# A change to a kernel

A Trainium2 kernel in Tile. Each change is traced through the code before it is run; then its result is given, and at the end why.

## The inputs

From the reference program:

~~~python
kernel_name = 'mk_adj_preln_d2_adj_512_1dd73d'
~~~

The reference program's inputs, by name, type and shape:

~~~text
x: float32 [128, 128, 512]
adj: float32 [128, 128, 128]
L0_gnn_W: float32 [8, 512, 64]
L0_gnn_b: float32 [8, 64]
L0_gnn_a_self: float32 [8, 64]
L0_gnn_a_neigh: float32 [8, 64]
L1_gnn_W1: float32 [1024, 512]
L1_gnn_b1: float32 [1024]
L1_gnn_gamma: float32 [1024]
L1_gnn_beta: float32 [1024]
L1_gnn_W2: float32 [512, 1024]
L1_gnn_b2: float32 [512]
~~~

## The kernel

This version passes the check below.

~~~python
from contextlib import ExitStack
import concourse.bass as bass
import concourse.tile as tile
from concourse import mybir
from concourse.masks import make_identity
from concourse._compat import with_exitstack
F32 = mybir.dt.float32
AF = mybir.ActivationFunctionType
ALU = mybir.AluOpType
AX = mybir.AxisListType
P = 128
B = 32
NB = P // B
EPS = 1e-5
NEG_BIG = 1e10
SLOPE = 0.2
TINY = 1e-37
G = 2
STEP = 22.4
class Order:
    def __init__(self):
        self.todo = []
    def at(self, place, fn, *args):
        self.todo.append((place, len(self.todo), fn, args))
    def issue(self):
        for _, _, fn, args in sorted(self.todo, key=lambda t: t[:2]):
            fn(*args)
@with_exitstack
def gat_then_hypergraph_kernel(
    ctx: ExitStack,
    tc: tile.TileContext,
    x: bass.AP,
    adj: bass.AP,
    w0: bass.AP,
    b0: bass.AP,
    a_self: bass.AP,
    a_neigh: bass.AP,
    w1t: bass.AP,
    b1: bass.AP,
    gamma: bass.AP,
    beta: bass.AP,
    w2t: bass.AP,
    b2: bass.AP,
    out: bass.AP,
):
    nc = tc.nc
    N, C, F = x.shape
    H, _, U = w0.shape
    DH = w1t.shape[1]
    KF = F // P
    KH = DH // P
    HB = H // 2
    FB = HB * U
    QH = H // 4
    E = 2 * HB
    U1 = U + 1
    const = ctx.enter_context(tc.tile_pool(name="const", bufs=1))
    io = ctx.enter_context(tc.tile_pool(name="io", bufs=8))
    wk = ctx.enter_context(tc.tile_pool(name="wk", bufs=2))
    dr = ctx.enter_context(tc.tile_pool(name="dr", bufs=2, space=bass.MemoryType.DRAM))
    gp = ctx.enter_context(tc.tile_pool(name="gp", bufs=2))
    sm = ctx.enter_context(tc.tile_pool(name="sm", bufs=4))
    ps = ctx.enter_context(tc.tile_pool(name="ps", bufs=4, space=bass.MemoryType.PSUM))
    pa = ctx.enter_context(tc.tile_pool(name="pa", bufs=1, space=bass.MemoryType.PSUM))
    ctx.enter_context(tc.manual_schedule())
    def psum(name):
        return ps.tile([P, 512], F32, tag="ps", name=name)
    def psum4(name):
        return pa.tile([P, 4, 512], F32, tag="pa", name=name)
    ident = const.tile([P, P], F32, name="ident")
    make_identity(nc, ident)
    neghalf = const.tile([P, 1], F32, name="neghalf")
    nc.gpsimd.memset(neghalf, -0.5)
    S = [dict() for _ in range(N)]
    SP = [dict() for _ in range(N // G)]
    def load_x(n):
        S[n]["xt"] = io.tile([P, F], F32, tag="xt", name=f"xt_{n}")
        nc.sync.dma_start(S[n]["xt"], x[n])
    def load_adj(g):
        s = SP[g]
        s["at"] = gp.tile([P, G, P], F32, tag="at", name=f"at_{g}")
        nc.sync.dma_start(s["at"], adj[g * G : (g + 1) * G].rearrange("n c e -> c n e"))
        s["w"] = gp.tile([P, G, P], F32, tag="w", name=f"w_{g}")
        nc.sync.dma_start(s["w"], adj[g * G : (g + 1) * G, 0, :].partition_broadcast(P))
    load_x(0)
    load_adj(0)
    w0_sb = const.tile([P, KF, 2, FB + E], F32, name="w0_sb")
    w1_sb = const.tile([P, KF, DH], F32, name="w1_sb")
    w2_sb = const.tile([P, KH, F], F32, name="w2_sb")
    a_bc = []
    for s, a in enumerate((a_self, a_neigh)):
        t = wk.tile([P, H, U], F32, tag="h1", name=f"a_bc_{s}")
        nc.gpsimd.dma_start(
            t.rearrange("p h u -> p (h u)"),
            a.rearrange("h u -> (h u)").partition_broadcast(P),
        )
        a_bc.append(t)
    for k in range(KF):
        for b in range(2):
            nc.sync.dma_start(
                w0_sb[:, k, b, 0:FB].rearrange("p (h u) -> p h u", h=HB),
                w0[b * HB : (b + 1) * HB, k * P : (k + 1) * P, :].rearrange(
                    "h p u -> p h u"
                ),
            )
    load_x(1)
    b0_bc = const.tile([P, F], F32, name="b0_bc")
    nc.gpsimd.dma_start(b0_bc, b0.rearrange("h u -> (h u)").partition_broadcast(P))
    b1_bc = const.tile([P, DH], F32, name="b1_bc")
    nc.gpsimd.dma_start(b1_bc, b1.partition_broadcast(P))
    b2_bc = const.tile([P, F], F32, name="b2_bc")
    nc.gpsimd.dma_start(b2_bc, b2.partition_broadcast(P))
    gam = const.tile([P, KH], F32, name="gam")
    bet = const.tile([P, KH], F32, name="bet")
    def load_more():
        nc.sync.dma_start(w1_sb, w1t.rearrange("(k p) h -> p k h", p=P))
        nc.sync.dma_start(bet, beta.rearrange("(k p) -> p k", p=P))
        nc.sync.dma_start(gam, gamma.rearrange("(k p) -> p k", p=P))
        nc.sync.dma_start(w2_sb, w2t.rearrange("(k p) o -> p k o", p=P))
    bw_bc = const.tile([P, F], F32, name="bw_bc")
    def score_weights():
        for s in range(2):
            for k in range(KF):
                for b in range(2):
                    prod = wk.tile([P, HB, U], F32, tag="v", name=f"prod_{s}_{k}_{b}")
                    nc.vector.tensor_tensor(
                        prod,
                        w0_sb[:, k, b, 0:FB].rearrange("p (h u) -> p h u", h=HB),
                        a_bc[s][:, b * HB : (b + 1) * HB, :],
                        ALU.mult,
                    )
                    nc.vector.tensor_reduce(
                        w0_sb[:, k, b, FB + s * HB : FB + (s + 1) * HB],
                        prod,
                        AX.X,
                        ALU.add,
                    )
    EW = P + QH
    pads = []
    for i in range(2):
        pad = const.tile([P, 2 * EW], F32, name=f"pad_{i}")
        nc.vector.memset(pad, 0.0)
        nc.vector.memset(
            pad[:, 0:P].rearrange("p (q y) -> p q y", y=32)[:, :, QH : 2 * QH], 1.0
        )
        nc.vector.memset(
            pad[:, P : 2 * P].rearrange("p (q y) -> p q y", y=32)[:, :, 0:QH], 1.0
        )
        pads.append(pad)
    dh = const.tile([P, QH], F32, name="dh")
    iq = ident.rearrange("p (q y) -> p q y", y=32)
    for j in range(QH):
        nc.vector.tensor_reduce(
            dh[:, j : j + 1], iq[:, :, j : 2 * QH : QH], AX.XY, ALU.add
        )
    diag = const.tile([P, QH, P], F32, name="diag")
    nc.vector.tensor_copy(diag, dh.unsqueeze(2).to_broadcast([P, QH, P]))
    NF = 3
    feats = []
    for i in range(NF):
        t = const.tile([P, H, U1], F32, name=f"feats_{i}")
        nc.gpsimd.memset(t[:, :, U : U + 1], 1.0)
        feats.append(t)
    def second_weights():
        bw_ps = psum("bw_ps")
        for k in range(KH):
            nc.tensor.matmul(
                bw_ps,
                bet[:, k : k + 1].to_broadcast([P, P]),
                w2_sb[:, k],
                start=(k == 0),
                stop=(k == KH - 1),
            )
        nc.vector.tensor_copy(bw_bc, bw_ps)
        for k in range(KH):
            nc.vector.tensor_scalar(
                w2_sb[:, k], w2_sb[:, k], gam[:, k : k + 1], None, ALU.mult
            )
        mean_w = const.tile([P, P], F32, name="mean_w")
        nc.vector.memset(mean_w, 1.0 / DH)
        cm_ps = psum("cm_ps")
        for k in range(KH):
            nc.tensor.matmul(
                cm_ps, mean_w, w2_sb[:, k], start=(k == 0), stop=(k == KH - 1)
            )
        for k in range(KH):
            nc.vector.tensor_tensor(w2_sb[:, k], w2_sb[:, k], cm_ps, ALU.subtract)
    def norm_stats(n, key, pieces):
        st = sm.tile([P, len(pieces), 6], F32, tag="st", name=f"st_{key}{n}")
        for j, piece in enumerate(pieces):
            nc.vector.bn_stats(st[:, j, :], piece)
        S[n]["st" + key] = st
    def norm_rstd(n, key):
        mv = sm.tile([P, 2], F32, tag="mv", name=f"mv_{key}{n}")
        nc.vector.bn_aggr(mv, S[n].pop("st" + key))
        ve = sm.tile([P, 1], F32, tag="ve", name=f"ve_{key}{n}")
        nc.gpsimd.tensor_scalar(ve, mv[:, 1:2], EPS, None, ALU.add)
        rstd = sm.tile([P, 1], F32, tag="rstd" + key, name=f"rstd_{key}{n}")
        nc.gpsimd.tensor_tensor(rstd, ve, neghalf, ALU.pow)
        S[n]["mv" + key], S[n]["rstd" + key] = mv, rstd
    def norm_relu(n, key, out, xt):
        mv, rstd = S[n].pop("mv" + key), S[n].pop("rstd" + key)
        nmr = sm.tile([P, 1], F32, tag="nmr" + key, name=f"nmr_{key}{n}")
        nc.gpsimd.tensor_scalar(nmr, mv[:, 0:1], -1.0, rstd, ALU.mult, ALU.mult)
        nc.scalar.activation(out, xt, AF.Relu, bias=nmr, scale=rstd)
    def send(n, key, rows, k):
        d = dr.tile([P, NB, k * B], F32, tag=key + "d", name=f"{key}d_{n}")
        S[n][key + "d"] = d
        nc.sync.dma_start(d, rows.rearrange("p b k y -> p b (k y)"))
    def fetch(n, key, k):
        d = S[n].pop(key + "d")
        m = wk.tile([P, NB, k * B], F32, tag=key + "m", name=f"{key}m_{n}")
        S[n][key + "m"] = m
        for b in range(NB):
            nc.sync.dma_start(
                m[b * B : (b + 1) * B], d[:, b, :].rearrange("(a x) r -> x a r", x=B)
            )
    def turn(n, key, k, tag):
        S[n][tag] = wk.tile([P, k, P], F32, tag=tag, name=f"{tag}_{n}")
        nc.vector.transpose(
            S[n][tag].rearrange("p k (a x) -> p k a x", x=B),
            S[n].pop(key + "m").rearrange("p a (k y) -> p k a y", y=B),
        )
    def adj_masks(g):
        s = SP[g]
        s["neg"] = gp.tile([P, G, P], F32, tag="neg", name=f"neg_{g}")
        nc.gpsimd.tensor_scalar(s["neg"], s["at"], 1.0, NEG_BIG, ALU.subtract, ALU.mult)
        s["hm"] = gp.tile([P, G, P], F32, tag="hm", name=f"hm_{g}")
        nc.vector.tensor_scalar(s["hm"], s["at"], 0.0, None, ALU.not_equal)
        hw = gp.tile([P, G, P], F32, tag="hw", name=f"hw_{g}")
        nc.vector.tensor_tensor(hw, s["hm"], s.pop("w"), ALU.mult)
        deg = sm.tile([P, G], F32, tag="deg", name=f"deg_{g}")
        nc.vector.tensor_reduce(deg, hw, AX.X, ALU.add)
        pos = sm.tile([P, G], F32, tag="pos", name=f"pos_{g}")
        nc.vector.tensor_scalar(pos, deg, 0.0, None, ALU.is_gt)
        nc.vector.tensor_scalar(deg, deg, TINY, None, ALU.max)
        nc.vector.reciprocal(deg, deg)
        s["dn"] = gp.tile([P, G], F32, tag="dn", name=f"dn_{g}", bufs=4)
        nc.vector.tensor_tensor(s["dn"], deg, pos, ALU.mult)
    def adj_turn(g):
        s = SP[g]
        s["a_ps"] = psum(f"a_{g}")
        hm = s.pop("hm")
        for i in range(G):
            nc.tensor.transpose(s["a_ps"][:, i * P : (i + 1) * P], hm[:, i, :], ident)
    def adj_weigh(g):
        s = SP[g]
        a_v = s.pop("a_ps")[:, : G * P].rearrange("p (g c) -> p g c", g=G)
        s["hmT"] = gp.tile([P, G, P], F32, tag="hmT", name=f"hmT_{g}")
        nc.scalar.copy(s["hmT"], a_v)
        be = sm.tile([P, G], F32, tag="be", name=f"be_{g}")
        nc.vector.tensor_reduce(be, s["hmT"], AX.X, ALU.add)
        nc.vector.tensor_scalar(be, be, 1.0, None, ALU.max)
        nc.vector.reciprocal(be, be)
        s["hmb"] = gp.tile([P, G, P], F32, tag="hmb", name=f"hmb_{g}")
        for i in range(G):
            nc.vector.tensor_scalar(
                s["hmb"][:, i, :], s["hmT"][:, i, :], be[:, i : i + 1], None, ALU.mult
            )
    def adj_square(g):
        s = SP[g]
        s["k_ps"] = psum(f"k_{g}")
        hmT, hmb = s.pop("hmT"), s.pop("hmb")
        for i in range(G):
            nc.tensor.matmul(
                s["k_ps"][:, i * P : (i + 1) * P],
                hmT[:, i, :],
                hmb[:, i, :],
                start=True,
                stop=True,
            )
    def adj_keep(g):
        s = SP[g]
        s["kk"] = gp.tile([P, G, P], F32, tag="kk", name=f"kk_{g}", bufs=4)
        nc.scalar.copy(
            s["kk"].rearrange("p g c -> p (g c)"), s.pop("k_ps")[:, : G * P]
        )
    def relu_x(n):
        s = S[n]
        s["xn"] = wk.tile([P, NB, KF, B], F32, tag="xn", name=f"xn_{n}")
        norm_relu(
            n,
            "a",
            s["xn"].rearrange("p b k y -> p k b y"),
            s["xt"].rearrange("p (k b y) -> p k b y", k=KF, y=B),
        )
    def features(n):
        s = S[n]
        s["f"] = psum4(f"f_{n}")
        hT = s.pop("hT")
        for k in range(KF):
            for b in range(2):
                nc.tensor.matmul(
                    s["f"][:, b, 0 : FB + E],
                    hT[:, k, :],
                    w0_sb[:, k, b, :],
                    start=(k == 0),
                    stop=(k == KF - 1),
                )
    def keep_features(n):
        s = S[n]
        f = s.pop("f")
        pad = pads[n % 2]
        for t in range(2):
            nc.vector.tensor_copy(
                pad[:, t * EW : t * EW + P]
                .rearrange("p (b q y) -> p b q y", b=2, y=32)[:, :, :, 0:QH],
                f[:, 0:2, FB + t * HB : FB + (t + 1) * HB].rearrange(
                    "p b (q j) -> p b q j", j=QH
                ),
            )
        nc.vector.tensor_tensor(
            feats[n % NF].rearrange("p (b h) u -> p b h u", b=2)[:, :, :, 0:U],
            f[:, 0:2, 0:FB].rearrange("p b (h u) -> p b h u", u=U),
            b0_bc.rearrange("p (b h u) -> p b h u", b=2, u=U),
            ALU.add,
        )
    def turn_e(n):
        s = S[n]
        s["eT"] = psum(f"eT_{n}")
        pad = pads[n % 2]
        for t in range(2):
            nc.tensor.transpose(
                s["eT"][:, t * P : (t + 1) * P], pad[:, t * P : (t + 1) * P], ident
            )
    def keep_e(n):
        s = S[n]
        eT = s.pop("eT")
        s["lt"] = wk.tile([P, P], F32, tag="lt", name=f"lt_{n}")
        nc.scalar.copy(s["lt"], eT[:, 0:P])
        s["rt"] = wk.tile([P, QH, P], F32, tag="rt", name=f"rt_{n}")
        nc.vector.tensor_tensor(
            s["rt"], diag, eT[:, P : 2 * P].unsqueeze(1).to_broadcast([P, QH, P]), ALU.mult
        )
    def scores(n):
        s = S[n]
        s["d"] = psum4(f"d_{n}")
        lt, rt = s.pop("lt"), s.pop("rt")
        for q in range(4):
            rows = slice(32 * q, 32 * q + 2 * QH)
            nc.tensor.matmul(
                s["d"][:, q, 0 : QH * P],
                lt[rows, :],
                rt[rows].rearrange("k h j -> k (h j)"),
                start=True,
                stop=True,
            )
    def leaky(n):
        s = S[n]
        d = s.pop("d")[:, :, 0 : QH * P]
        s["sc"] = wk.tile([P, H, P], F32, tag="sc", name=f"sc_{n}")
        part = s["sc"].rearrange("p (q h) j -> p q (h j)", q=4)
        nc.scalar.mul(part, d, SLOPE)
        s["dp"] = d, part
    def leaky_max(n):
        d, part = S[n].pop("dp")
        nc.vector.tensor_tensor(part, d, part, ALU.max)
    def mask(n):
        s = S[n]
        neg = SP[n // G]["neg"][:, n % G : n % G + 1, :]
        nc.gpsimd.tensor_tensor(s["sc"], s["sc"], neg.to_broadcast([P, H, P]), ALU.add)
    def row_max(n):
        s = S[n]
        s["nmx"] = sm.tile([P, H], F32, tag="nmx", name=f"nmx_{n}")
        nc.vector.tensor_reduce(s["nmx"], s["sc"], AX.X, ALU.max, negate=True)
    def exps(n):
        s = S[n]
        nmx, sc = s.pop("nmx"), s.pop("sc")
        s["pp"] = wk.tile([P, NB, H, B], F32, tag="pp", name=f"pp_{n}")
        for h in range(H):
            nc.scalar.activation(
                s["pp"][:, :, h, :],
                sc[:, h, :].rearrange("p (b y) -> p b y", y=B),
                AF.Exp,
                bias=nmx[:, h : h + 1],
            )
    def attend(n):
        s = S[n]
        s["av"] = psum4(f"av_{n}")
        pT = s.pop("pT")
        for h in range(H):
            b, j = divmod(h, HB)
            nc.tensor.matmul(
                s["av"][:, b, j * U1 : (j + 1) * U1],
                pT[:, h, :],
                feats[n % NF][:, h, :],
                start=True,
                stop=True,
            )
    def add_attention(n):
        s = S[n]
        av = s.pop("av")[:, 0:2, 0 : HB * U1].rearrange("p b (h u) -> p b h u", u=U1)
        rsum = sm.tile([P, 2, HB], F32, tag="rsum", name=f"rsum_{n}")
        nc.vector.reciprocal(rsum, av[:, :, :, U])
        o = wk.tile([P, 2, HB, U], F32, tag="o", name=f"o_{n}")
        for b in range(2):
            nc.vector.scalar_tensor_tensor(
                o[:, b],
                av[:, b, :, 0:U],
                0.0,
                rsum[:, b, :].unsqueeze(2).to_broadcast([P, HB, U]),
                ALU.max,
                ALU.mult,
            )
        nc.gpsimd.tensor_tensor(
            s["xt"], s["xt"], o.rearrange("p b h u -> p (b h u)"), ALU.add
        )
    def relu_h(n):
        s = S[n]
        s["h1"] = wk.tile([P, F], F32, tag="h1", name=f"h1_{n}")
        norm_relu(n, "b", s["h1"], s["xt"])
    def first_conv(n):
        s = S[n]
        s["z"] = psum(f"z_{n}")
        for k in range(KF):
            nc.tensor.matmul(
                s["z"][:, k * P : (k + 1) * P],
                s["h1"][:, k * P : (k + 1) * P],
                SP[n // G]["kk"][:, n % G, :],
                start=True,
                stop=True,
            )
    def keep_z(n):
        s = S[n]
        s["zT"] = wk.tile([P, KF, P], F32, tag="zT", name=f"zT_{n}")
        nc.scalar.copy(s["zT"].rearrange("p k c -> p (k c)"), s.pop("z"))
    def residual(n):
        s = S[n]
        nc.gpsimd.tensor_tensor(s["xt"], s["xt"], s["h1"], ALU.add)
        nc.gpsimd.tensor_tensor(s["xt"], s["xt"], b2_bc, ALU.add)
    def hidden(n, q, part):
        s = S[n]
        if part == 0:
            s[f"u{q}"] = psum(f"u_{n}_{q}")
        for k in range(part * KF // 2, (part + 1) * KF // 2):
            nc.tensor.matmul(
                s[f"u{q}"],
                s["zT"][:, k, :],
                w1_sb[:, k, q * 512 : (q + 1) * 512],
                start=(k == 0),
                stop=(k == KF - 1),
            )
    def keep_hidden(n, q):
        s = S[n]
        cols = slice(q * 512, (q + 1) * 512)
        if q == 0:
            s["r"] = wk.tile([P, NB, KH, B], F32, tag="r", name=f"r_{n}")
        a = wk.tile([P, 512], F32, tag="a", name=f"a_{n}_{q}")
        nc.vector.scalar_tensor_tensor(
            a,
            s.pop(f"u{q}"),
            SP[n // G]["dn"][:, n % G : n % G + 1],
            b1_bc[:, cols],
            ALU.mult,
            ALU.add,
        )
        nc.scalar.activation(
            s["r"][:, :, q * 4 : (q + 1) * 4, :].rearrange("p b k y -> p k b y"),
            a.rearrange("p (k b y) -> p k b y", k=4, y=B),
            AF.Relu,
        )
    def outward(n, ks):
        s = S[n]
        if 0 in ks:
            s["vp"] = psum(f"v_{n}")
        for k in ks:
            nc.tensor.matmul(
                s["vp"],
                s["rT"][:, k, :],
                w2_sb[:, k, :],
                start=(k == 0),
                stop=(k == KH - 1),
            )
    def keep_v(n):
        s = S[n]
        s["v"] = wk.tile([P, F], F32, tag="v", name=f"v_{n}")
        s.pop("mvc")
        nc.vector.scalar_tensor_tensor(
            s["v"], s.pop("vp"), s.pop("rstdc"), bw_bc, ALU.mult, ALU.add
        )
    def second_conv(n):
        s = S[n]
        s["y"] = psum(f"y_{n}")
        nc.tensor.matmul(
            s["y"], SP[n // G]["kk"][:, n % G, :], s.pop("v"), start=True, stop=True
        )
    def finish(n):
        s = S[n]
        nc.vector.scalar_tensor_tensor(
            s["xt"],
            s.pop("y"),
            SP[n // G]["dn"][:, n % G : n % G + 1],
            s["xt"],
            ALU.mult,
            ALU.add,
        )
        nc.sync.dma_start(out[n], s.pop("xt"))
    order = Order()
    order.at(-15.5, score_weights)
    order.at(-14, load_more)
    order.at(1.5 * STEP, second_weights)
    for n in range(N):
        t = n * STEP
        if n % G == 0:
            g = n // G
            if g:
                order.at(t - 48, load_adj, g)
            order.at(t - 19.2, adj_masks, g)
            order.at(t - STEP + 11.6, adj_turn, g)
            order.at(t - STEP + 12.0, adj_weigh, g)
            order.at(t + 11.6, adj_square, g)
            order.at(t + 12.1, adj_keep, g)
        if n > 1:
            order.at(t - 34, load_x, n)
        order.at(t - 22, lambda n: norm_stats(n, "a", [S[n]["xt"]]), n)
        order.at(t - 21.5, norm_rstd, n, "a")
        order.at(t - 15.3, relu_x, n)
        order.at(t - 14.3, lambda n: send(n, "x", S[n].pop("xn"), KF), n)
        order.at(t - 11.3, lambda n: fetch(n, "x", KF), n)
        order.at(t - 4.6, lambda n: turn(n, "x", KF, "hT"), n)
        order.at(t, features, n)
        order.at(t + 3.6, keep_features, n)
        order.at(t + 6.2, turn_e, n)
        order.at(t + 6.5, keep_e, n)
        order.at(t + 8.2, scores, n)
        order.at(t + 8.9, leaky, n)
        order.at(t + 10.0, leaky_max, n)
        order.at(t + 11.3, mask, n)
        order.at(t + 13.7, row_max, n)
        order.at(t + 15.0, exps, n)
        order.at(t + 17.7, lambda n: send(n, "p", S[n].pop("pp"), H), n)
        order.at(t + 20.9, lambda n: fetch(n, "p", H), n)
        t += STEP
        order.at(t + 5, lambda n: turn(n, "p", H, "pT"), n)
        order.at(t + 15, attend, n)
        order.at(t + 16.7, add_attention, n)
        order.at(t + 19.4, lambda n: norm_stats(n, "b", [S[n]["xt"]]), n)
        order.at(t + 20.2, norm_rstd, n, "b")
        order.at(t + 21.3, relu_h, n)
        t += STEP
        order.at(t - 0.2, residual, n)
        order.at(t + 3.6, first_conv, n)
        order.at(t + 4.5, keep_z, n)
        order.at(t + 6.4, hidden, n, 0, 0)
        order.at(t + 8.8, hidden, n, 0, 1)
        order.at(t + 10.5, keep_hidden, n, 0)
        order.at(t + 12.0, hidden, n, 1, 0)
        order.at(t + 13.5, hidden, n, 1, 1)
        order.at(t + 15.1, keep_hidden, n, 1)
        order.at(t + 18.4, lambda n: send(n, "r", S[n]["r"], KH), n)
        order.at(
            t + 17.1,
            lambda n: norm_stats(
                n,
                "c",
                [
                    S[n]["r"][:, q * 2 : (q + 1) * 2].rearrange("p b k y -> p (b k y)")
                    for q in range(2)
                ],
            ),
            n,
        )
        order.at(t + 18, norm_rstd, n, "c")
        order.at(t + 21.8, lambda n: fetch(n, "r", KH), n)
        t += STEP
        order.at(t + 8.2, lambda n: turn(n, "r", KH, "rT"), n)
        order.at(t + 17, outward, n, range(6))
        t += STEP
        order.at(t + 4.4, outward, n, range(6, KH))
        order.at(t + 7.2, keep_v, n)
        order.at(t + 11.0, second_conv, n)
        order.at(t + 12.0, finish, n)
    order.issue()
def kernel(**inputs):
    import numpy as np
    import concourse.bacc as bacc
    from concourse.bass_utils import run_bass_kernel_spmd
    nc = bacc.Bacc("TRN2", target_bir_lowering=False, num_devices=1)
    given = [
        ("x", inputs["x"]),
        ("adj", inputs["adj"]),
        ("w0", inputs["L0_gnn_W"]),
        ("b0", inputs["L0_gnn_b"]),
        ("a_self", inputs["L0_gnn_a_self"]),
        ("a_neigh", inputs["L0_gnn_a_neigh"]),
        ("w1t", np.asarray(inputs["L1_gnn_W1"]).T),
        ("b1", inputs["L1_gnn_b1"]),
        ("gamma", inputs["L1_gnn_gamma"]),
        ("beta", inputs["L1_gnn_beta"]),
        ("w2t", np.asarray(inputs["L1_gnn_W2"]).T),
        ("b2", inputs["L1_gnn_b2"]),
    ]
    arrays, args = {}, []
    for name, a in given:
        a = np.ascontiguousarray(a)
        arrays[f"in_{name}"] = a
        args.append(
            nc.dram_tensor(
                f"in_{name}", a.shape, mybir.dt.from_np(a.dtype), kind="ExternalInput"
            ).ap()
        )
    out = nc.dram_tensor("out_0", arrays["in_x"].shape, F32, kind="ExternalOutput").ap()
    with tile.TileContext(nc) as tc:
        gat_then_hypergraph_kernel(tc, *args, out)
    r = run_bass_kernel_spmd(nc, [arrays], core_ids=[0])
    return r.results[0]["out_0"]
~~~

## The check

Each version is built for the chip and then run in the instruction-level simulator with its race detector on. The run must end, and the outputs must be finite and agree with the reference within bounds. A version can fail by a data race, a semaphore race, a deadlock, NaN or inf, wrong values, a read of memory that it has not written, or a refusal by the build. The simulator fills memory that was never written with NaN and refuses most reads of bytes that still belong to an earlier tile. Tile gives a tile its slot at its first write; tiles of one tag take their slots in the order in which the code first writes them, while other ready work may be reordered; a deadlock over slots is found when the kernel is built.

## Change 1, to the kernel above

~~~diff
--- before.py
+++ after.py
@@ -17,6 +17,9 @@
 TINY = 1e-37
 G = 2
 STEP = 22.4
+FILL = 11.0
+LEAD = 5 * (STEP - FILL)
+IO = 13
 class Order:
     def __init__(self):
         self.todo = []
@@ -55,7 +58,7 @@
     E = 2 * HB
     U1 = U + 1
     const = ctx.enter_context(tc.tile_pool(name="const", bufs=1))
-    io = ctx.enter_context(tc.tile_pool(name="io", bufs=8))
+    io = ctx.enter_context(tc.tile_pool(name="io", bufs=IO))
     wk = ctx.enter_context(tc.tile_pool(name="wk", bufs=2))
     dr = ctx.enter_context(tc.tile_pool(name="dr", bufs=2, space=bass.MemoryType.DRAM))
     gp = ctx.enter_context(tc.tile_pool(name="gp", bufs=2))
@@ -83,19 +86,24 @@
         s["w"] = gp.tile([P, G, P], F32, tag="w", name=f"w_{g}")
         nc.sync.dma_start(s["w"], adj[g * G : (g + 1) * G, 0, :].partition_broadcast(P))
     load_x(0)
+    ROWS = (a_self, a_neigh, b0, b1, b2)
+    rows = const.tile([1, 4 * F + DH], F32, name="rows")
+    gb = const.tile([2 * KH, P], F32, name="gb")
+    at_row = 0
+    row_of = []
+    for v in ROWS:
+        flat = v.rearrange("h u -> (h u)") if len(v.shape) == 2 else v
+        width = flat.shape[0]
+        nc.scalar.dma_start(rows[:, at_row : at_row + width], flat.unsqueeze(0))
+        row_of.append(at_row)
+        at_row += width
+    nc.scalar.dma_start(gb[0:KH], gamma.rearrange("(k p) -> k p", p=P))
+    nc.scalar.dma_start(gb[KH : 2 * KH], beta.rearrange("(k p) -> k p", p=P))
     load_adj(0)
     w0_sb = const.tile([P, KF, 2, FB + E], F32, name="w0_sb")
     w1_sb = const.tile([P, KF, DH], F32, name="w1_sb")
     w2_sb = const.tile([P, KH, F], F32, name="w2_sb")
-    a_bc = []
-    for s, a in enumerate((a_self, a_neigh)):
-        t = wk.tile([P, H, U], F32, tag="h1", name=f"a_bc_{s}")
-        nc.gpsimd.dma_start(
-            t.rearrange("p h u -> p (h u)"),
-            a.rearrange("h u -> (h u)").partition_broadcast(P),
-        )
-        a_bc.append(t)
-    for k in range(KF):
+    def load_w0(k):
         for b in range(2):
             nc.sync.dma_start(
                 w0_sb[:, k, b, 0:FB].rearrange("p (h u) -> p h u", h=HB),
@@ -103,38 +111,51 @@
                     "h p u -> p h u"
                 ),
             )
-    load_x(1)
+    def load_w1():
+        nc.sync.dma_start(w1_sb, w1t.rearrange("(k p) h -> p k h", p=P))
+    def load_w2():
+        nc.sync.dma_start(w2_sb, w2t.rearrange("(k p) o -> p k o", p=P))
+    ones = const.tile([1, P], F32, name="ones")
+    nc.vector.memset(ones, 1.0)
     b0_bc = const.tile([P, F], F32, name="b0_bc")
-    nc.gpsimd.dma_start(b0_bc, b0.rearrange("h u -> (h u)").partition_broadcast(P))
     b1_bc = const.tile([P, DH], F32, name="b1_bc")
-    nc.gpsimd.dma_start(b1_bc, b1.partition_broadcast(P))
     b2_bc = const.tile([P, F], F32, name="b2_bc")
-    nc.gpsimd.dma_start(b2_bc, b2.partition_broadcast(P))
-    gam = const.tile([P, KH], F32, name="gam")
-    bet = const.tile([P, KH], F32, name="bet")
-    def load_more():
-        nc.sync.dma_start(w1_sb, w1t.rearrange("(k p) h -> p k h", p=P))
-        nc.sync.dma_start(bet, beta.rearrange("(k p) -> p k", p=P))
-        nc.sync.dma_start(gam, gamma.rearrange("(k p) -> p k", p=P))
-        nc.sync.dma_start(w2_sb, w2t.rearrange("(k p) o -> p k o", p=P))
     bw_bc = const.tile([P, F], F32, name="bw_bc")
-    def score_weights():
-        for s in range(2):
-            for k in range(KF):
-                for b in range(2):
-                    prod = wk.tile([P, HB, U], F32, tag="v", name=f"prod_{s}_{k}_{b}")
-                    nc.vector.tensor_tensor(
-                        prod,
-                        w0_sb[:, k, b, 0:FB].rearrange("p (h u) -> p h u", h=HB),
-                        a_bc[s][:, b * HB : (b + 1) * HB, :],
-                        ALU.mult,
-                    )
-                    nc.vector.tensor_reduce(
-                        w0_sb[:, k, b, FB + s * HB : FB + (s + 1) * HB],
-                        prod,
-                        AX.X,
-                        ALU.add,
-                    )
+    gbT = const.tile([P, 2 * KH], F32, name="gbT")
+    gmean = const.tile([P, KH], F32, name="gmean")
+    a_bc = [psum(f"a_bc_{t}") for t in range(2)]
+    an_bc = wk.tile([P, F], F32, tag="h1", name="an_bc")
+    def spread(out, at):
+        nc.tensor.matmul(out, ones, rows[:, at : at + F], start=True, stop=True)
+    def score_rows():
+        for t in range(2):
+            spread(a_bc[t], row_of[t])
+        nc.scalar.copy(an_bc, a_bc[1])
+    def score_weights(k):
+        for t in range(2):
+            prod = wk.tile([P, 2, FB], F32, tag=("v", "zT")[t], name=f"prod_{t}_{k}")
+            (nc.vector, nc.gpsimd)[t].tensor_tensor(
+                prod,
+                w0_sb[:, k, :, 0:FB],
+                (a_bc[0], an_bc)[t].rearrange("p (b c) -> p b c", b=2),
+                ALU.mult,
+            )
+            nc.vector.tensor_reduce(
+                w0_sb[:, k, :, FB + t * HB : FB + (t + 1) * HB],
+                prod.rearrange("p b (h u) -> p b h u", u=U),
+                AX.X,
+                ALU.add,
+            )
+    def bias_rows(i, out):
+        for q in range(out.shape[1] // F):
+            t = psum(f"bias_{i}_{q}")
+            spread(t, row_of[i] + q * F)
+            nc.scalar.copy(out[:, q * F : (q + 1) * F], t)
+    def turn_gb():
+        t = psum("gb_ps")
+        nc.tensor.transpose(t[:, 0 : 2 * KH], gb, ident[0 : 2 * KH, 0 : 2 * KH])
+        nc.vector.tensor_copy(gbT, t[:, 0 : 2 * KH])
+        nc.vector.tensor_scalar(gmean, gbT[:, 0:KH], 1.0 / DH, None, ALU.mult)
     EW = P + QH
     pads = []
     for i in range(2):
@@ -155,36 +176,31 @@
         )
     diag = const.tile([P, QH, P], F32, name="diag")
     nc.vector.tensor_copy(diag, dh.unsqueeze(2).to_broadcast([P, QH, P]))
-    NF = 3
+    NF = 4
     feats = []
     for i in range(NF):
         t = const.tile([P, H, U1], F32, name=f"feats_{i}")
         nc.gpsimd.memset(t[:, :, U : U + 1], 1.0)
         feats.append(t)
-    def second_weights():
-        bw_ps = psum("bw_ps")
-        for k in range(KH):
+    sw = {}
+    def second_rows(key, ks):
+        if 0 in ks:
+            sw[key] = psum(f"{key}_ps")
+        col = gbT[:, KH : 2 * KH] if key == "bw" else gmean
+        for k in ks:
             nc.tensor.matmul(
-                bw_ps,
-                bet[:, k : k + 1].to_broadcast([P, P]),
+                sw[key],
+                col[:, k : k + 1].to_broadcast([P, P]),
                 w2_sb[:, k],
                 start=(k == 0),
                 stop=(k == KH - 1),
             )
-        nc.vector.tensor_copy(bw_bc, bw_ps)
+    def second_weights():
+        nc.scalar.copy(bw_bc, sw["bw"])
         for k in range(KH):
-            nc.vector.tensor_scalar(
-                w2_sb[:, k], w2_sb[:, k], gam[:, k : k + 1], None, ALU.mult
-            )
-        mean_w = const.tile([P, P], F32, name="mean_w")
-        nc.vector.memset(mean_w, 1.0 / DH)
-        cm_ps = psum("cm_ps")
-        for k in range(KH):
-            nc.tensor.matmul(
-                cm_ps, mean_w, w2_sb[:, k], start=(k == 0), stop=(k == KH - 1)
-            )
-        for k in range(KH):
-            nc.vector.tensor_tensor(w2_sb[:, k], w2_sb[:, k], cm_ps, ALU.subtract)
+            nc.vector.scalar_tensor_tensor(
+                w2_sb[:, k], w2_sb[:, k], gbT[:, k : k + 1], sw["cm"], ALU.mult, ALU.subtract
+            )
     def norm_stats(n, key, pieces):
         st = sm.tile([P, len(pieces), 6], F32, tag="st", name=f"st_{key}{n}")
         for j, piece in enumerate(pieces):
@@ -209,14 +225,16 @@
         nc.sync.dma_start(d, rows.rearrange("p b k y -> p b (k y)"))
     def fetch(n, key, k):
         d = S[n].pop(key + "d")
-        m = wk.tile([P, NB, k * B], F32, tag=key + "m", name=f"{key}m_{n}")
+        m = wk.tile(
+            [P, NB, k * B], F32, tag=key + "m", name=f"{key}m_{n}", bufs=1 + (key == "p")
+        )
         S[n][key + "m"] = m
         for b in range(NB):
             nc.sync.dma_start(
                 m[b * B : (b + 1) * B], d[:, b, :].rearrange("(a x) r -> x a r", x=B)
             )
-    def turn(n, key, k, tag):
-        S[n][tag] = wk.tile([P, k, P], F32, tag=tag, name=f"{tag}_{n}")
+    def turn(n, key, k, tag, bufs=2):
+        S[n][tag] = wk.tile([P, k, P], F32, tag=tag, name=f"{tag}_{n}", bufs=bufs)
         nc.vector.transpose(
             S[n][tag].rearrange("p k (a x) -> p k a x", x=B),
             S[n].pop(key + "m").rearrange("p a (k y) -> p k a y", y=B),
@@ -227,15 +245,15 @@
         nc.gpsimd.tensor_scalar(s["neg"], s["at"], 1.0, NEG_BIG, ALU.subtract, ALU.mult)
         s["hm"] = gp.tile([P, G, P], F32, tag="hm", name=f"hm_{g}")
         nc.vector.tensor_scalar(s["hm"], s["at"], 0.0, None, ALU.not_equal)
-        hw = gp.tile([P, G, P], F32, tag="hw", name=f"hw_{g}")
-        nc.vector.tensor_tensor(hw, s["hm"], s.pop("w"), ALU.mult)
+        hw = s.pop("w")
+        nc.vector.tensor_tensor(hw, s["hm"], hw, ALU.mult)
         deg = sm.tile([P, G], F32, tag="deg", name=f"deg_{g}")
         nc.vector.tensor_reduce(deg, hw, AX.X, ALU.add)
         pos = sm.tile([P, G], F32, tag="pos", name=f"pos_{g}")
         nc.vector.tensor_scalar(pos, deg, 0.0, None, ALU.is_gt)
         nc.vector.tensor_scalar(deg, deg, TINY, None, ALU.max)
         nc.vector.reciprocal(deg, deg)
-        s["dn"] = gp.tile([P, G], F32, tag="dn", name=f"dn_{g}", bufs=4)
+        s["dn"] = gp.tile([P, G], F32, tag="dn", name=f"dn_{g}", bufs=8)
         nc.vector.tensor_tensor(s["dn"], deg, pos, ALU.mult)
     def adj_turn(g):
         s = SP[g]
@@ -271,7 +289,7 @@
             )
     def adj_keep(g):
         s = SP[g]
-        s["kk"] = gp.tile([P, G, P], F32, tag="kk", name=f"kk_{g}", bufs=4)
+        s["kk"] = gp.tile([P, G, P], F32, tag="kk", name=f"kk_{g}", bufs=6)
         nc.scalar.copy(
             s["kk"].rearrange("p g c -> p (g c)"), s.pop("k_ps")[:, : G * P]
         )
@@ -326,9 +344,9 @@
     def keep_e(n):
         s = S[n]
         eT = s.pop("eT")
-        s["lt"] = wk.tile([P, P], F32, tag="lt", name=f"lt_{n}")
+        s["lt"] = wk.tile([P, P], F32, tag="lt", bufs=1, name=f"lt_{n}")
         nc.scalar.copy(s["lt"], eT[:, 0:P])
-        s["rt"] = wk.tile([P, QH, P], F32, tag="rt", name=f"rt_{n}")
+        s["rt"] = wk.tile([P, QH, P], F32, tag="rt", bufs=1, name=f"rt_{n}")
         nc.vector.tensor_tensor(
             s["rt"], diag, eT[:, P : 2 * P].unsqueeze(1).to_broadcast([P, QH, P]), ALU.mult
         )
@@ -392,7 +410,7 @@
         av = s.pop("av")[:, 0:2, 0 : HB * U1].rearrange("p b (h u) -> p b h u", u=U1)
         rsum = sm.tile([P, 2, HB], F32, tag="rsum", name=f"rsum_{n}")
         nc.vector.reciprocal(rsum, av[:, :, :, U])
-        o = wk.tile([P, 2, HB, U], F32, tag="o", name=f"o_{n}")
+        o = wk.tile([P, 2, HB, U], F32, tag="o", name=f"o_{n}", bufs=1)
         for b in range(2):
             nc.vector.scalar_tensor_tensor(
                 o[:, b],
@@ -496,21 +514,33 @@
         )
         nc.sync.dma_start(out[n], s.pop("xt"))
     order = Order()
-    order.at(-15.5, score_weights)
-    order.at(-14, load_more)
-    order.at(1.5 * STEP, second_weights)
+    order.at(-30, score_rows)
+    for k in range(KF):
+        order.at(-40 + k, load_w0, k)
+        order.at(-12 + k, score_weights, k)
+    order.at(-12, bias_rows, 2, b0_bc)
+    order.at(-11.5, turn_gb)
+    order.at(-6, load_w1)
+    order.at(9.5, bias_rows, 3, b1_bc)
+    order.at(9.6, bias_rows, 4, b2_bc)
+    order.at(9.7, load_w2)
+    order.at(30.1, second_rows, "bw", range(4))
+    order.at(34.1, second_rows, "bw", range(4, KH))
+    order.at(38.1, second_rows, "cm", range(4))
+    order.at(42.1, second_rows, "cm", range(4, KH))
+    order.at(46, second_weights)
     for n in range(N):
-        t = n * STEP
+        t = max(n * FILL, n * STEP - LEAD)
         if n % G == 0:
             g = n // G
             if g:
                 order.at(t - 48, load_adj, g)
             order.at(t - 19.2, adj_masks, g)
-            order.at(t - STEP + 11.6, adj_turn, g)
-            order.at(t - STEP + 12.0, adj_weigh, g)
+            order.at(t - 10.8, adj_turn, g)
+            order.at(t - 10.4, adj_weigh, g)
             order.at(t + 11.6, adj_square, g)
             order.at(t + 12.1, adj_keep, g)
-        if n > 1:
+        if n > 0:
             order.at(t - 34, load_x, n)
         order.at(t - 22, lambda n: norm_stats(n, "a", [S[n]["xt"]]), n)
         order.at(t - 21.5, norm_rstd, n, "a")
@@ -528,10 +558,10 @@
         order.at(t + 11.3, mask, n)
         order.at(t + 13.7, row_max, n)
         order.at(t + 15.0, exps, n)
-        order.at(t + 17.7, lambda n: send(n, "p", S[n].pop("pp"), H), n)
-        order.at(t + 20.9, lambda n: fetch(n, "p", H), n)
+        order.at(t + 18.3, lambda n: send(n, "p", S[n].pop("pp"), H), n)
+        order.at(t + 21.2, lambda n: fetch(n, "p", H), n)
         t += STEP
-        order.at(t + 5, lambda n: turn(n, "p", H, "pT"), n)
+        order.at(t + 8.4, lambda n: turn(n, "p", H, "pT"), n)
         order.at(t + 15, attend, n)
         order.at(t + 16.7, add_attention, n)
         order.at(t + 19.4, lambda n: norm_stats(n, "b", [S[n]["xt"]]), n)
@@ -546,8 +576,8 @@
         order.at(t + 10.5, keep_hidden, n, 0)
         order.at(t + 12.0, hidden, n, 1, 0)
         order.at(t + 13.5, hidden, n, 1, 1)
-        order.at(t + 15.1, keep_hidden, n, 1)
-        order.at(t + 18.4, lambda n: send(n, "r", S[n]["r"], KH), n)
+        order.at(t + 14.9, keep_hidden, n, 1)
+        order.at(t + 16.9, lambda n: send(n, "r", S[n]["r"], KH), n)
         order.at(
             t + 17.1,
             lambda n: norm_stats(
@@ -561,9 +591,9 @@
             n,
         )
         order.at(t + 18, norm_rstd, n, "c")
-        order.at(t + 21.8, lambda n: fetch(n, "r", KH), n)
+        order.at(t + 19.6, lambda n: fetch(n, "r", KH), n)
         t += STEP
-        order.at(t + 8.2, lambda n: turn(n, "r", KH, "rT"), n)
+        order.at(t + 5.2, lambda n: turn(n, "r", KH, "rT", 3), n)
         order.at(t + 17, outward, n, range(6))
         t += STEP
         order.at(t + 4.4, outward, n, range(6, KH))
~~~

### Trace

1. Hunks in order.
- Constants: `FILL`, `LEAD` = 57, `IO` = 13 slots for tag `xt`.
- Preamble: `rows` [1, 3072] and `gb` [16, 128], loaded on the scalar queue. The GpSimd broadcast loads go.
- `load_w0`, `load_w1`, `load_w2`, `ones`, `gbT`, `gmean`; `a_bc` as two `ps` tiles; `an_bc` in tag `h1`.
- `score_weights(k)` takes products in tags `v` and `zT`; `bias_rows` and `turn_gb` are new.
- `NF` = 4. `second_rows` holds `bw` and `cm` in `ps`; `second_weights` is fused.
- Slots: `xm`, `rm`, `lt`, `rt`, `o` drop to 1; `rT` 3; `dn` 8; `kk` 6; `hw` becomes `w` in place.
- Schedule: t = max(11n, 22.4n-57), with several offsets moved.

2. Shapes follow from the code: F = 512, DH = 1024, KF = 4, KH = 8. H = 8 and U = 64 are taken, giving QH = 2 and FB+E = 264. H = 16 would have overfilled SBUF already in the passing version.

3. Space in bytes per partition, padded to 32.
- const: ident 512, neghalf 32, rows 12288, gb 512, w0 8448, w1 16384, w2 16384, ones 512, b0 2048, b1 4096, b2 2048, bw 2048, gbT 64, gmean 32, pads 2112, dh 32, diag 1024, feats 8320. Sum 76896.
- io: 13 × 2048 = 26624.
- wk with two slots: h1, v, xn, hT, zT, a (4096 each, 24576) and pp, pm, pT, sc, r (8192 each, 40960). rT is 12288. Single slots: xm 2048, rm 4096, lt 512, rt 1024, o 2048. Sum 87552.
- gp: six tags of 2048, dn 256, kk 6144. Sum 18688.
- sm: (64 + 12·32)·4 = 1792.
- Total 211552. The Trainium skill (SBUF) gives about 208 KiB usable. About 1,200 bytes remain. It fits, narrowly; any scratch inside `make_identity` is not printed.

4. Row contents. `row_of` = 0, 512, 1024, 1536, 2560 for a_self, a_neigh, b0, b1, b2; the end is 3072 = 4F+DH. `bias_rows(3, b1_bc)` runs q = 0, 1 and reads 1536 and 2048, which is b1. `spread` multiplies `ones` [1,128] by [1,512] into one 2 KiB bank, so each partition gets the row exactly. Legal.

5. `turn_gb`: in [16,128], identity [16,16], out [128,16], all fp32. Columns 0..7 are gamma and 8..15 beta, matching `gbT[:, KH : 2 * KH]` for `bw`. `gb` is filled by two DMAs before the transpose in code order.

6. Second-layer algebra. The old code scaled w2 by gamma, then subtracted its mean over DH. Now `cm` = Σ (gamma/DH)·w2 over unscaled w2, and `w2*gamma - cm` is formed. Is w2 still raw when read? The matmuls stand at 30.1 to 42.1 and the writes at 46; `load_w2` stands at 9.7. The result is the same. The fused op has one PSUM tensor input, `sw["cm"]`, and an SBUF pointer scalar.

7. Score products. `nc.vector` reads `a_bc[0]` from PSUM and w0 from SBUF, one PSUM input. `nc.gpsimd` reads `an_bc`, the SBUF copy, so GpSimd never touches PSUM. The reduction writes [P,2,4] into columns FB + 4t, the same ones as before. It stands at -12 to -9, before `features(0)` at 0 and after `load_w0` at -40 to -37.

8. Start of `ps` (4 banks): a_bc_0 and a_bc_1 at -30, bias_2_0 at -12, gb_ps at -11.5, a_0 at -10.8. Does a_0 wait for a_bc_0, last read at -9? Slots come from a free pool, and a_bc_1 ended with its copy while bias_2_0 and gb_ps have finished readers too. No cycle.

9. `pa` holds a single slot, so f, d and av must not interleave. f is [t, t+3.6], d [t+8.2, t+10.0], av [t+37.4, t+39.1]. Starts are 0, 11, 22, 33, 44, 55, 77.4, 99.8, 122.2.
- av_0 37.4–39.1 lies between f_3's end at 36.6 and d_3 at 41.2.
- av_2 59.4–61.1 lies between 58.6 and 63.2.
- av_4 81.4–83.1 lies between f_6's end at 81.0 and d_6 at 85.6.
- av_5 92.4–94.1 and av_6 114.8–116.5 are clear; later ones fall at +15 of the next batch.
All disjoint.

10. `ps` later: z [t+48.4, 49.3], u0 [51.2, 55.3], u1 [56.8, 59.7], v [84.2, 96.8], y [100.6, 101.6], eT [6.2, 6.5], a [T-10.8, -10.4], k [T+11.6, 12.1], plus the tiles of `bias_rows` at 9.5 and 9.6, bw [30.1, 46] and cm [38.1, 46].
- 33–46: bw, cm and one short tile, 3.
- 95.2: v_0, v_1, u0_4, 3.
- 106.2: v_1, eT_7, v_2, u0_5, exactly 4.
- 128.6: v_3, v_4, eT_8, u0_6, 4.
- 134.2: v_4, y_3, k_4, u1_6, 4.
- 173.4, steady: v_6, eT_10, u0_8, 3.
Five never stand open, so no first write precedes the releases it needs.

11. Single slots, least spacing 11: xm t-11.3 to t-4.6 (6.7), rm t+64.4 to t+72.4 (8.0), lt and rt 1.7, o within one function. Each last read precedes the next first write.

12. Other tags. pm lives 9.6, zT 9.0, h1 4.7; rT 21.6 against 3 × 11. `rstdc` lives t+62.8 to t+96.8, 34, with 4 slots: the fourth is written at 95.8 and the fifth at 106.8, after the release at 96.8. `neg_0` is last read at mask(1), 22.3, and neg_2 is written at 24.8. at_2 loads at -4, after masks(0) at -19.2. kk_0 ends at 111.6 while kk_6 starts near 224. xt_0 ends at 101.6 while load_x(13) stands at 200.2.

13. Shared constants: `feats[0]` is read at 37.4 and rewritten by batch 4 at 47.6; batch 1 at 48.4 against 58.6. Pads are read at t+6.2 and rewritten at t+25.6 or later. With `NF` = 3, batch 3 would have overwritten at 36.6; 4 closes that.

14. Moved reads: b0_bc -12 before 3.6; b2_bc 9.6 before residual(0) 44.6; b1_bc 9.5 before 55.3; w1 -6 before 51.2; load_x(1) -23 before its statistics at -11. send r at t+61.7 follows keep_hidden 1 at t+59.7, and its fetch follows at t+64.4. In `adj_masks`, `hw` overwrites `w` elementwise with no later reader.

15. Weighing. Nothing found fails on every schedule. The riskiest places are the roughly 1,200 spare bytes and `ps` at four open tiles. `o`, `xm`, `rm`, `lt` and `rt` at one slot close the first; `keep_v` at t+7.2, releasing v before a fifth tile, closes the second. The forecast is a pass, with a small residual chance of a refusal for space or a slot deadlock.

Verdict before the run: it passes the check (chance of passing: 86 in 100).

### Result

The version passed the check.

## Why change 1 passed

A near version deadlocked:

~~~text
DeadlockException: Deadlock detected!
Tile dn_4_1280 (needed by I-1281, InstTensorTensor from kernel.py::255) is waiting for a slot of tag 'dn' of pool 'gp' (bufs=4); all of that tag's slots are held by dn_0_171, dn_1_285, dn_2_447, dn_3_780.
If the tiles on a line above must be live at the same time, raise bufs= for their tag or give some of them another tag.
  line 631, in kernel: with tile.TileContext(nc) as tc:
~~~

From that version to this one (the hunks that bear on the fault; 8 others are left out):

~~~diff
--- before.py
+++ after.py
@@ -252,5 +254,5 @@
         nc.vector.tensor_scalar(deg, deg, TINY, None, ALU.max)
         nc.vector.reciprocal(deg, deg)
-        s["dn"] = gp.tile([P, G], F32, tag="dn", name=f"dn_{g}", bufs=4)
+        s["dn"] = gp.tile([P, G], F32, tag="dn", name=f"dn_{g}", bufs=8)
         nc.vector.tensor_tensor(s["dn"], deg, pos, ALU.mult)
     def adj_turn(g):
~~~

The easiest place to break was tag `dn`. `adj_masks` writes dn_g at T-19.2, and the last reader is `finish` of the group's second batch, at t+101.6. Batches now start at 0, 11, 22, ..., 99.8, 122.2, so dn_4 is written at 103.0 while dn_0 is read by `finish(1)` at 112.6. dn_1, dn_2 and dn_3 end at 134.6, 156.6 and 201.4, so five tiles are live at 103.0.

The near version had `bufs=4`, and its message says exactly this: dn_4_1280 waits while dn_0 to dn_3 hold every slot. The writer, `nc.vector.tensor_tensor(s["dn"], deg, pos, ALU.mult)`, and the releasing `finish` are both vector instructions, and the code issues the writer first under `manual_schedule()`. The slot therefore cannot free.

`bufs=8` closes it. The printed times never need more than five: dn_5 is written at 147.8, after dn_0 and dn_1 end. In the kernel before the change, at 22.4 per batch, dn_4 came at 160.0 and dn_0 ended at 124.0, so four sufficed. The rule comes from the message and the code's order.

The other hunks do not answer this message. `NF = 4` guards another fault: with 3, `keep_features(3)` at 36.6 precedes `attend(0)` at 37.4 (not run).

On a chip. No chip run of this version is shown, and a pass in the simulator leaves that open.

The trace in hindsight. The forecast was right, but the trace never tested the place where the near version broke. `dn` appears only in step 1's list and step 3's bytes, and step 12, "Other tags", gives no lifetime for it, so the interval 103.0 against 112.6 was never set down. Steps 9 to 13 time many of the other shared slots, though not all (`r`, `pT` and `hmT` get no lifetime), and their recounted times hold. Step 13 rightly found what `NF = 4` prevents. Step 3's total recounts to 211552 bytes, about 1,200 under the usable space of about 212,800; it left open the unprinted scratch of `make_identity`, and the pass settles that the kernel builds. The pass also settles step 15's doubt over four open `ps` tiles.

To carry over. When a change brings the starts of pipelined batches closer, compare for every tag whose tiles are released in the order of their first writes, even a tiny one such as `dn`, the first write of tile g+bufs with the last read of tile g in issue order.
